# Four attention layers with relative positions, group norm and residual projection

A Trainium2 kernel in raw Bass, and a series of changes to it. Each change is traced through the code, then its result is given.

The kernel runs 96 units (four layers, two images, twelve heads), each as 18 key tiles of 128 keys against 2304 queries. PE computes score blocks into three PSUM banks, ScalarE applies Exp into a ring of three `probs` slots, and PE multiplies those by the values in `vu`, whose ones column yields the softmax denominator. The table from `schedule()` places the side work (group norm, projections, relative terms, row maxima) between score blocks, on three further PSUM banks. Queries, keys and relative terms are split into a float32r high part and a low remainder and pass through DRAM scratch, which SP stores and reloads into `image`, `moving`, `keys`, `mkeys` and `full`. Every order between engines and DMAs rests on hand-written semaphore waits.

## The inputs

The reference program's inputs, by name, type and shape:

~~~text
x: float32 [2, 48, 48, 192]
L0_conv_qkv_w: float32 [192, 576]
L0_conv_qkv_b: float32 [576]
L0_conv_proj_w: float32 [192, 192]
L0_conv_proj_b: float32 [192]
L0_conv_rel_pos_h: float32 [95, 16]
L0_conv_rel_pos_w: float32 [95, 16]
L1_conv_qkv_w: float32 [192, 576]
L1_conv_qkv_b: float32 [576]
L1_conv_proj_w: float32 [192, 192]
L1_conv_proj_b: float32 [192]
L1_conv_rel_pos_h: float32 [31, 16]
L1_conv_rel_pos_w: float32 [31, 16]
L2_conv_qkv_w: float32 [192, 576]
L2_conv_qkv_b: float32 [576]
L2_conv_proj_w: float32 [192, 192]
L2_conv_proj_b: float32 [192]
L2_conv_rel_pos_h: float32 [63, 16]
L2_conv_rel_pos_w: float32 [63, 16]
L3_conv_Wqkv: float32 [192, 576]
L3_conv_Wproj: float32 [192, 192]
L3_conv_bproj: float32 [192]
L3_conv_rel_pos_h: float32 [63, 16]
L3_conv_rel_pos_w: float32 [63, 16]
~~~

## The kernel

This version passes the check below.

~~~python
from contextlib import ExitStack
import concourse.bass as bass
from concourse import mybir
F32 = mybir.dt.float32
F32R = mybir.dt.float32r
I32 = mybir.dt.int32
ACT = mybir.ActivationFunctionType
ALU = mybir.AluOpType
AX = mybir.AxisListType
LAYERS, IMAGES, SIDE, CH, HEADS = 4, 2, 48, 192, 12
GROUPS, EPS = 32, 1e-5
DH = CH // HEADS
N = SIDE * SIDE
TOK = IMAGES * N
HALF = CH // 2
P = 128
STAGES = LAYERS * IMAGES
UNITS = STAGES * HEADS
THIRDS, WIDE = 3, 16
CHUNKS = 6
TILES = THIRDS * CHUNKS
BLK = 384
NB = N // BLK
QT = N // P
MAXB = 5
QCOL = N // 8
RING = 3
BANKS = 3
K_ROWS = 113
TBW = 2 * SIDE
KEEP = 4
ATTEND_AT = 2
SEED = 1597463007.0
def unit(u):
    s, h = divmod(u, HEADS)
    return s // IMAGES, s % IMAGES, h
def schedule():
    plan = {u: [[[] for _ in range(6)] for _ in range(TILES)] for u in range(-3, UNITS + 2)}
    first = [("gn", 0, 0), ("gn", 0, 1)] + [("qk", 0, m, g) for m in range(3) for g in range(NB)] \
        + [("v", 0, k) for k in range(QT // 2)]
    for k, item in enumerate(first):
        plan[-3][k // 2][k % 2].append(item)
    for u in range(-2, UNITS):
        for t in range(TILES):
            n, q = (u + 1, t + KEEP) if t < TILES - KEEP else (u + 2, t + KEEP - TILES)
            if 0 <= n < UNITS:
                for m in range(MAXB):
                    plan[u][t][m].append(("max", n, q, m))
            if t < 12 and u + 2 < UNITS:
                plan[u][t][5].append(("rel", u + 2, t))
        if 0 <= u + 1 < UNITS:
            plan[u][TILES - KEEP][ATTEND_AT].insert(0, ("mt", u + 1))
        s, j = divmod(u, HEADS)
        if u < 0:
            continue
        late = []
        if s >= 1 and j in (1, 2):
            late = [("fin", s - 1, 3 * (j - 1) + g, m) for g in range(3) for m in range(2)]
        elif s + 1 < STAGES and j == 3:
            late = [("gn", s + 1, 0), None, None, ("gn", s + 1, 1)]
        elif s + 1 < STAGES and 4 <= j < 7:
            late = [("qk", s + 1, j - 4, g) for g in range(NB)]
        elif s + 1 < STAGES and 7 <= j < 9:
            late = [("v", s + 1, k) for k in range(6 * (j - 7), min(6 * (j - 6), QT // 2))]
        for k, item in enumerate(late):
            if item:
                plan[u][12 + k][5].append(item)
    last = [("fin", STAGES - 1, g, m) for g in range(NB) for m in range(2)]
    for k, item in enumerate(last):
        plan[UNITS + 1][k][0].append(item)
    return plan
ON_ACT = ("rel", "mt", "qk")
def counts(plan):
    place, order, of = {}, [], {True: 0, False: 0}
    for u in sorted(plan):
        for t in range(TILES):
            for i in range(6):
                for item in plan[u][t][i]:
                    on_act = item[0] in ON_ACT
                    of[on_act] += 1
                    place[item] = (len(order), of[on_act])
                    order.append(item)
    return place, order
def build(nc, a):
    plan = schedule()
    place, order = counts(plan)
    with ExitStack() as ctx:
        def sb(name, shape, dt=F32):
            return ctx.enter_context(nc.sbuf_tensor(name, shape, dt))
        def sem(name):
            return ctx.enter_context(nc.semaphore(name))
        qk_dram = nc.dram_tensor("qk_scratch", (IMAGES, HEADS * 4 * DH, N), F32).ap()
        rel_dram = nc.dram_tensor("rel_scratch", (3, 4 * SIDE, N), F32).ap()
        ao_dram = nc.dram_tensor("attention_scratch", (CH, TOK), F32).ap()
        x_dram = nc.dram_tensor("x_scratch", (CH, TOK), F32).ap()
        rec_dram = nc.dram_tensor("inverse_scratch", (P, QT), F32).ap()
        probs = sb("probs", [P, RING, N])
        moving = sb("moving", [P, THIRDS, N], F32R)
        keys = sb("keys", [P, 2, N], F32R)
        hi = sb("hi", [P, 2, N], F32R)
        mkeys = sb("mkeys", [P, 2, N], F32R)
        full = sb("full", [P, N])
        image = sb("image", [P, N], F32R)
        vall = sb("vall", [P, IMAGES * QT, CH])
        vu = sb("vu", [P, 2, QT, 32])
        xb = sb("xb", [HALF, 2, N])
        back = sb("back", [P, 6 * BLK])
        aob = back[0:HALF, :].rearrange("p (r t n) -> p r t n", r=3, t=2)
        stage = back[:, 0:2 * BLK].rearrange("p (r n) -> p r n", r=2)
        split_hi = sb("split_hi", [P, 2, BLK], F32R)
        split_lo = back[:, 2 * BLK:4 * BLK].rearrange("p (r n) -> p r n", r=2)
        wqk = sb("wqk", [HALF, 2, 2 * CH])
        wv = sb("wv", [HALF, 2, CH])
        wproj = sb("wproj", [HALF, 2, CH])
        bqk = sb("bqk", [P, 3])
        bqks = sb("bqks", [P, 3])
        bv = sb("bv", [P, CH])
        bproj = sb("bproj", [HALF, 2])
        qkscale = sb("qkscale", [P, 1])
        hlmask = sb("hlmask", [P, 2])
        tab = sb("tab", [P, LAYERS, 2, TBW], F32R)
        ident = sb("ident", [P, P])
        gmat = sb("gmat", [HALF, HALF])
        mpart = sb("mpart", [P, 2, QT, MAXB])
        mcol = sb("mcol", [P, 2, QT])
        mrow = sb("mrow", [QT, P], F32R)
        oraw = sb("oraw", [P, 2, QCOL])
        rden = sb("rden", [P, 2 * QCOL])
        den = sb("den", [P, QT])
        rec = sb("rec", [P, QT])
        stats = sb("stats", [HALF, 2, NB, 6])
        mv = sb("mv", [HALF, 2, 2])
        gm = sb("gm", [HALF, 2])
        gt = sb("gt", [HALF, 2])
        gv = sb("gv", [HALF, 2])
        gr = sb("gr", [HALF, 2])
        gn = sb("gn", [HALF, 2])
        c_keys, c_max = probs[:, 0, :], probs[:, 1, :]
        c_tab = probs[:, 2, 0:LAYERS * 2 * TBW].rearrange("p (l d k) -> p l d k", l=LAYERS, d=2)
        c_tabl = probs[:, 2, 1024:1024 + LAYERS * 2 * TBW].rearrange("p (l d k) -> p l d k", l=LAYERS, d=2)
        work = ctx.enter_context(nc.psum_tensor("work", [P, 8, 512], F32))
        sums, score, aux = work[:, 0:2, :], work[:, 2:2 + BANKS, :], work[:, 5:5 + BANKS, :]
        const_in = sem("const_in")
        const_set = sem("const_set")
        pool_set = sem("pool_set")
        w_in = sem("w_in")
        wp_in = sem("wp_in")
        x_in = sem("x_in")
        x_stored = sem("x_stored")
        ao_in = [sem(f"ao_in_{k}") for k in range(3)]
        ao_stored = sem("ao_stored")
        qk_stored = [sem("qk_stored_0"), sem("qk_stored_1")]
        image_in = sem("image_in")
        fullq_in = sem("fullq_in")
        mkeys_in = [sem("mkeys_in_0"), sem("mkeys_in_1")]
        keys_in = [sem("keys_in_0"), sem("keys_in_1")]
        slot_in = [sem(f"slot_in_{k}") for k in range(THIRDS)]
        rel_hi_stored = sem("rel_hi_stored")
        rel_lo_stored = sem("rel_lo_stored")
        den_in = sem("den_in")
        rec_stored = sem("rec_stored")
        rden_in = sem("rden_in")
        score_filled = sem("score_filled")
        score_read = sem("score_read")
        attended = sem("attended")
        for_act = sem("aux_filled_for_act")
        for_dve = sem("aux_filled_for_dve")
        act_read = sem("aux_read_by_act")
        dve_read = sem("aux_read_by_dve")
        o_read = sem("o_read")
        hi_ready = sem("hi_ready")
        lo_ready = sem("lo_ready")
        mcol_ready = sem("mcol_ready")
        rec_ready = sem("rec_ready")
        o_ready = sem("o_ready")
        vu_ready = sem("vu_ready")
        qk_split = sem("qk_split")
        split_link = sem("split_link")
        gn_link = sem("gn_link")
        gn_ready = sem("gn_ready")
        xn_ready = sem("xn_ready")
        bias_ready = sem("bias_ready")
        def tile_of(ap, c, third):
            at = (third * CHUNKS + c) * P
            return ap[:, at:at + P]
        block = ctx.enter_context(nc.Block())
        @block.sync
        def _(sp):
            def x_of(s):
                l, b = divmod(s, IMAGES)
                src = a["x"] if l == 0 else x_dram
                return src[:, b * N:(b + 1) * N].rearrange("(t p) n -> p t n", t=2)
            def x_load(s):
                sp.dma_start(xb[:, :, :], x_of(s)).then_inc(x_in, 16)
            def x_store(s):
                sp.wait_ge(dve_read, place["fin", s, NB - 1, 1][1])
                dst = (x_dram if s + IMAGES < STAGES else a["out"])[:, (s % IMAGES) * N:(s % IMAGES + 1) * N]
                sp.dma_start(dst.rearrange("(t p) n -> p t n", t=2), xb[:, :, :]).then_inc(x_stored, 16)
            def weights(l):
                for dst, name in ((wqk[:, :, :], "wqk"), (wv[:, :, :], "wv"), (bqk[:, :], "bqk"), (bv[:, :], "bv")):
                    sp.dma_start(dst, a[name][l]).then_inc(w_in, 16)
            def proj_weights(l):
                for dst, name in ((wproj[:, :, :], "wproj"), (bproj[:, :], "bproj")):
                    sp.dma_start(dst, a[name][l]).then_inc(wp_in, 16)
            def q_rows(u, part=None):
                _, b, h = unit(u)
                rows = qk_dram[b, h * 64:h * 64 + 32, :]
                return rows if part is None else rows[part * DH:(part + 1) * DH]
            def k_rows(u):
                _, b, h = unit(u)
                return qk_dram[b, h * 64 + 32:h * 64 + 64, :]
            def stage_stored(s):
                for k in range(2):
                    sp.wait_ge(qk_stored[k], 32 * 9 * (s + 1))
            def image_load(u):
                if u % HEADS == 0:
                    stage_stored(u // HEADS)
                if u:
                    sp.wait_ge(for_act, place["rel", u - 1, 11][1])
                sp.dma_start(image[0:64, :].bitcast(F32), q_rows(u).unsqueeze(0).broadcast_to((2, 32, N)))\
                  .then_inc(image_in, 16)
            def fullq_load(u):
                if u:
                    sp.wait_ge(rel_lo_stored, 32 * u)
                for p in (48, 112):
                    sp.dma_start(full[p:p + DH, :], q_rows(u, 0)).then_inc(fullq_in, 16)
            def mkeys_load(u):
                if u >= 2:
                    sp.wait_ge(dve_read, place["max", u - 2, QT - 1, MAXB - 1][1])
                for part, p in ((0, 48), (1, 112)):
                    sp.dma_start(mkeys[p:p + DH, u % 2, :].bitcast(F32), k_rows(u)[part * DH:(part + 1) * DH])\
                      .then_inc(mkeys_in[u % 2], 16)
            def keys_load(u):
                if u >= 2:
                    sp.wait_ge(score_filled, 6 * TILES * (u - 1))
                for part in range(2):
                    src = k_rows(u)[part * DH:(part + 1) * DH]
                    sp.dma_start(keys[32 * part:32 * part + 32, u % 2, :].bitcast(F32),
                                 src.unsqueeze(0).broadcast_to((2, DH, N))).then_inc(keys_in[u % 2], 16)
            def row_load(u, c, third):
                sp.dma_start(moving[96:112, third, :].bitcast(F32), rel_dram[u % 3, 16 * c:16 * c + 16, :])\
                  .then_inc(slot_in[third], 16)
            def slot_load(u, third):
                if third == 0:
                    sp.wait_ge(act_read, place["mt", u][1])
                sp.dma_start(moving[0:64, third, :].bitcast(F32), q_rows(u).unsqueeze(0).broadcast_to((2, 32, N)))\
                  .then_inc(slot_in[third], 16)
                sp.dma_start(moving[64:96, third, :].bitcast(F32),
                             rel_dram[u % 3, 2 * SIDE + 32 * third:2 * SIDE + 32 * third + 32, :])\
                  .then_inc(slot_in[third], 16)
                row_load(u, 0, third)
                sp.dma_start(moving[112:113, third, :].bitcast(F32), mrow[:, :].bitcast(F32))\
                  .then_inc(slot_in[third], 16)
            def rel_store(u, src, part, signal):
                to = rel_dram[u % 3]
                rows = to[0:2 * SIDE].rearrange("(c x r) n -> c x r n", x=2, r=8)[:, part]
                cols = to[2 * SIDE:4 * SIDE].rearrange("(c x r) n -> c x r n", x=2, r=16)[:, part]
                sp.dma_start(rows, src[0:SIDE]).then_inc(signal, 16)
                sp.dma_start(cols, src[64:64 + SIDE]).then_inc(signal, 16)
            def den_load(u):
                sp.wait_ge(o_read, 2 * (u + 1))
                sp.dma_start(den[:, :], oraw[DH::32, :, :].rearrange("j s n -> j (s n)")).then_inc(den_in, 16)
            def rec_store(u):
                sp.wait_ge(rec_ready, u + 1)
                sp.dma_start(rec_dram, rec[:, :]).then_inc(rec_stored, 16)
            def rden_load(u):
                sp.wait_ge(rec_stored, 16 * (u + 1))
                if u:
                    sp.wait_ge(ao_stored, 64 * u)
                src = rec_dram.rearrange("(j x) n -> j (x n)", j=4)
                sp.dma_start(rden[:, :], src.unsqueeze(1).broadcast_to((4, 32, 2 * QCOL))).then_inc(rden_in, 16)
            def ao_store(u):
                _, b, h = unit(u)
                sp.wait_ge(o_ready, u + 1)
                to = ao_dram[h * DH:(h + 1) * DH, b * N:(b + 1) * N].rearrange("r (j n) -> r j n", j=4)
                for j in range(4):
                    sp.dma_start(to[:, j, :], rden[32 * j:32 * j + DH, :]).then_inc(ao_stored, 16)
            def ao_load(s, g):
                k = s * NB + g
                if g == 0:
                    sp.wait_ge(ao_stored, 64 * HEADS * (s + 1))
                    if s + 1 < STAGES or s:
                        stage_stored(min(s + 1, STAGES - 1))
                if g >= 3:
                    sp.wait_ge(for_dve, place["fin", s, g - 3, 1][1])
                sp.dma_start(aob[:, k % 3, :, :],
                             ao_dram[:, s % IMAGES * N + g * BLK:s % IMAGES * N + (g + 1) * BLK]
                             .rearrange("(t p) n -> p t n", t=2)).then_inc(ao_in[k % 3], 16)
            def qk_store(s, m, g):
                k = (s * 3 + m) * NB + g
                sp.wait_ge(qk_split, k + 1)
                to = qk_dram[s % IMAGES, m * 256:(m + 1) * 256, g * BLK:(g + 1) * BLK]\
                    .rearrange("(e x r) n -> e x r n", x=2, r=DH)
                for part, src in ((0, split_hi[:, k % 2, :].bitcast(F32)), (1, split_lo[:, k % 2, :])):
                    sp.dma_start(to[:, part], src).then_inc(qk_stored[k % 2], 16)
            for dst, name in ((c_keys, "key_onehot"), (c_max, "max_onehot"), (c_tab, "rel"), (ident[:, :], "ident"),
                              (gmat[:, :], "gmat"), (qkscale[:, :], "qkscale"), (hlmask[:, :], "hlmask")):
                sp.dma_start(dst, a[name]).then_inc(const_in, 16)
            x_load(0)
            weights(0)
            proj_weights(0)
            for m in range(3):
                for g in range(NB):
                    qk_store(0, m, g)
            sp.wait_ge(const_set, 5)
            sp.wait_ge(pool_set, 3)
            image_load(0)
            fullq_load(0)
            mkeys_load(0)
            mkeys_load(1)
            keys_load(0)
            keys_load(1)
            for u in range(-2, UNITS):
                s, j = divmod(u, HEADS) if u >= 0 else (-1, -1)
                if u >= 0 and u + 2 < UNITS:
                    mkeys_load(u + 2)
                if u >= 1 and u + 1 < UNITS:
                    keys_load(u + 1)
                if j == 0:
                    sp.wait_ge(for_dve, place["v", s, QT // 2 - 1][1])
                    x_load(s - 1 if s else 1)
                    if s % 2 and s + 1 < STAGES:
                        sp.wait_ge(dve_read, place["v", s, QT // 2 - 1][1])
                        weights((s + 1) // 2)
                if j == 5 and s % 2 == 0 and s:
                    sp.wait_ge(for_dve, place["fin", s - 1, NB - 1, 1][1])
                    sp.wait_ge(dve_read, place["fin", s - 1, NB - 1, 1][1])
                    proj_weights(s // 2)
                if j == 3 and s:
                    x_store(s - 1)
                if u == UNITS - 4:
                    sp.wait_ge(x_stored, 16 * (STAGES - 1))
                    x_load(STAGES - 1)
                for t in range(TILES):
                    if u >= 0:
                        sp.wait_ge(score_filled, 6 * (TILES * u + t + 1))
                    if u >= 0 and t + 3 < TILES:
                        row_load(u, (t + 3) // 3, t % 3)
                    if t == 1 and u >= 1:
                        den_load(u - 1)
                    if t == 5 and u >= 1:
                        rec_store(u - 1)
                    if t == 6 and u >= 1:
                        rden_load(u - 1)
                    if t == 9 and u >= 1:
                        ao_store(u - 1)
                    if t == 10 and s >= 1 and j == 1:
                        for g in range(3):
                            ao_load(s - 1, g)
                    if t == 10 and s >= 1 and j == 2:
                        for g in range(3, NB):
                            ao_load(s - 1, g)
                    if t == 12 and u + 3 < UNITS:
                        image_load(u + 3)
                    if t == 13 and 0 <= u + 1 < UNITS:
                        sp.wait_ge(rel_hi_stored, 32 * (u + 2))
                        sp.wait_ge(rel_lo_stored, 32 * (u + 2))
                    if t == 13 and u + 2 < UNITS:
                        sp.wait_ge(hi_ready, NB * (u + 3))
                        rel_store(u + 2, hi[:, (u + 2) % 2, :].bitcast(F32), 0, rel_hi_stored)
                    if t == 14 and u + 2 < UNITS:
                        sp.wait_ge(lo_ready, NB * (u + 3))
                        rel_store(u + 2, full[:, :], 1, rel_lo_stored)
                    if t == 17 and u + 3 < UNITS:
                        fullq_load(u + 3)
                    if t >= TILES - 3 and 0 <= u + 1 < UNITS:
                        slot_load(u + 1, t % 3)
                    if s + 1 < STAGES and 4 <= j < 7 and t >= 14:
                        qk_store(s + 1, j - 4, t - 14)
                    if s + 1 < STAGES and 5 <= j < 8 and t < 2:
                        qk_store(s + 1, j - 5, t + 4)
            den_load(UNITS - 1)
            rec_store(UNITS - 1)
            rden_load(UNITS - 1)
            ao_store(UNITS - 1)
            for g in range(NB):
                ao_load(STAGES - 1, g)
            x_store(STAGES - 1)
            sp.wait_ge(x_stored, 16 * STAGES)
        @block.gpsimd
        def _(pool):
            pool.memset(vu[:, :, :, DH:32], 0.0).then_inc(pool_set, 1)
            pool.wait_ge(pool_set, 1)
            pool.memset(vu[:, :, :, DH:DH + 1], 1.0).then_inc(pool_set, 1)
            pool.wait_ge(pool_set, 2)
            pool.memset(image[64:128, :].bitcast(F32), 0.0).then_inc(pool_set, 1)
            pool.wait_ge(pool_set, 3)
            def values(u):
                _, b, h = unit(u)
                if h == 0:
                    pool.wait_ge(dve_read, place["v", u // HEADS, QT // 2 - 1][1])
                if u >= 2:
                    pool.wait_ge(attended, TILES * (u - 1))
                pool.tensor_copy(vu[:, u % 2, :, 0:DH], vall[:, b * QT:(b + 1) * QT, h * DH:(h + 1) * DH])\
                    .then_inc(vu_ready, 1)
            def low(u, r):
                cols = slice(r * BLK, (r + 1) * BLK)
                pool.wait_ge(hi_ready, NB * u + r + 1)
                pool.tensor_tensor(full[:, cols], full[:, cols], hi[:, u % 2, cols].bitcast(F32), ALU.subtract)\
                    .then_inc(lo_ready, 1)
            def normalise(u):
                pool.wait_ge(rden_in, 16 * (u + 1))
                pool.tensor_tensor(rden[:, :], oraw[:, :, :].rearrange("p s n -> p (s n)"), rden[:, :], ALU.mult)\
                    .then_inc(o_ready, 1)
            def split(s, m, g):
                k = (s * 3 + m) * NB + g
                pool.wait_ge(act_read, place["qk", s, m, g][1])
                if k >= 2:
                    pool.wait_ge(qk_stored[k % 2], 32 * (k // 2))
                pool.tensor_copy(split_hi[:, k % 2, :], stage[:, k % 2, :]).then_inc(split_link, 1)
                pool.wait_ge(split_link, k + 1)
                pool.tensor_tensor(split_lo[:, k % 2, :], stage[:, k % 2, :], split_hi[:, k % 2, :].bitcast(F32),
                                   ALU.subtract).then_inc(qk_split, 1)
            for m in range(3):
                for g in range(NB):
                    split(0, m, g)
            for u in range(-2, UNITS):
                s, j = divmod(u, HEADS) if u >= 0 else (-1, -1)
                if 0 <= u + 1 < UNITS:
                    values(u + 1)
                if u >= 1:
                    normalise(u - 1)
                if u + 2 < UNITS:
                    for r in range(NB):
                        low(u + 2, r)
                if s + 1 < STAGES and 4 <= j < 7:
                    for g in range(NB):
                        split(s + 1, j - 4, g)
            normalise(UNITS - 1)
        @block.scalar
        def _(act):
            def rel_out(u, r, bank):
                if r == 0 and u:
                    act.wait_ge(rel_lo_stored, 32 * u)
                    act.wait_ge(hi_ready, NB * u)
                if r < 6:
                    to = full[0:SIDE, :].rearrange("p (s h w) -> p h s w", s=THIRDS, w=WIDE)[:, 8 * r:8 * r + 8]
                    act.activation(to, bank[0:SIDE, 0:BLK].rearrange("p (h s w) -> p h s w", s=THIRDS, w=WIDE), ACT.Copy)\
                       .then_inc(act_read, 1)
                else:
                    to = full[64:64 + SIDE, :].rearrange("p (s h w) -> p s h w", s=THIRDS, w=WIDE)
                    to = to[:, (r - 6) // 2, :, 8 * (r % 2):8 * (r % 2) + 8]
                    act.activation(to, bank[0:SIDE, 0:BLK].rearrange("p (w h) -> p h w", w=8), ACT.Copy)\
                       .then_inc(act_read, 1)
            def consume(item):
                n, count = place[item]
                bank = aux[:, n % BANKS, :]
                act.wait_ge(for_act, count)
                if item[0] == "rel":
                    rel_out(item[1], item[2], bank)
                elif item[0] == "mt":
                    u = item[1]
                    if u:
                        for third in range(THIRDS):
                            act.wait_ge(slot_in[third], 144 * u - 80)
                    act.activation(mrow[:, :], bank[0:QT, 0:P], ACT.Copy).then_inc(act_read, 1)
                else:
                    _, s, m, g = item
                    k = (s * 3 + m) * NB + g
                    if g == 0 and m == 0 and s % 2 == 0:
                        act.wait_ge(bias_ready, s // 2 + 1)
                    if s and m == 0 and g == 0:
                        if s >= 2:
                            act.wait_ge(for_dve, place["fin", s - 2, NB - 1, 1][1])
                    if k >= 2:
                        act.wait_ge(qk_split, k - 1)
                    act.activation(stage[:, k % 2, :], bank[:, 0:BLK], ACT.Identity, bias=bqks[:, m:m + 1],
                                   scale=qkscale[:, 0:1]).then_inc(act_read, 1)
            act.wait_ge(const_in, 16 * 7)
            for u in range(-3, UNITS + 2):
                for t in range(TILES):
                    for i in range(6):
                        if 0 <= u < UNITS:
                            tile = TILES * u + t
                            if i == 0 and tile >= RING:
                                act.wait_ge(attended, tile - RING + 1)
                            act.wait_ge(score_filled, 6 * tile + i + 1)
                            act.activation(probs[:, tile % RING, i * BLK:(i + 1) * BLK],
                                           score[:, (6 * tile + i) % BANKS, 0:BLK], ACT.Exp).then_inc(score_read, 1)
                        for item in plan[u][t][i]:
                            if item[0] in ON_ACT:
                                consume(item)
        @block.vector
        def _(dve):
            links = [0]
            def link(ins):
                links[0] += 1
                ins.then_inc(gn_link, 1)
                dve.wait_ge(gn_link, links[0])
            dve.wait_ge(const_in, 16 * 7)
            for b in range(2):
                dve.tensor_copy(keys[:, b, :], c_keys).then_inc(const_set, 1)
                dve.tensor_copy(mkeys[:, b, :], c_max).then_inc(const_set, 1)
            link(dve.tensor_copy(tab[:, :, :, :], c_tab))
            link(dve.tensor_tensor(c_tabl, c_tab, tab[:, :, :, :].bitcast(F32), ALU.subtract))
            link(dve.tensor_scalar(c_tabl, c_tabl, hlmask[:, 1:2], None, ALU.mult))
            dve.scalar_tensor_tensor(out=tab[:, :, :, :], in0=tab[:, :, :, :].bitcast(F32), scalar=hlmask[:, 0:1],
                                     in1=c_tabl, op0=ALU.mult, op1=ALU.add).then_inc(const_set, 1)
            dve.wait_ge(const_set, 5)
            def stat(s, k):
                m, g = k % 2, k // 2
                if s >= 2:
                    dve.wait_ge(dve_read, place["fin", s - 2, g, m][1])
                else:
                    dve.wait_ge(x_in, 16 * (s + 1))
                return dve.bn_stats(stats[:, m, g, :], xb[:, m, g * BLK:(g + 1) * BLK])
            def aggregate(s, last):
                link(last)
                if s % 2 == 0:
                    dve.wait_ge(w_in, 64 * (s // 2 + 1))
                    dve.tensor_scalar(bqks[:, :], bqk[:, :], qkscale[:, 0:1], None, ALU.mult).then_inc(bias_ready, 1)
                dve.bn_aggr(mv[:, 0, :], stats[:, 0, :, :])
                dve.bn_aggr(mv[:, 1, :], stats[:, 1, :, :]).then_inc(gn_ready, 1)
                dve.wait_ge(gn_ready, 2 * s + 1)
            def group_mean(s, bank):
                link(dve.tensor_copy(gm[:, :], bank[0:HALF, 0:2]))
                link(dve.tensor_tensor(gt[:, :], mv[:, :, 0], gm[:, :], ALU.subtract))
                link(dve.tensor_tensor(gt[:, :], gt[:, :], gt[:, :], ALU.mult))
                dve.tensor_tensor(gv[:, :], gt[:, :], mv[:, :, 1], ALU.add).then_inc(gn_ready, 1)
            def group_scale(bank):
                link(dve.tensor_scalar(gv[:, :], bank[0:HALF, 0:2], EPS, None, ALU.add))
                link(dve.tensor_scalar(gr[:, :].bitcast(I32), gv[:, :].bitcast(I32), -0.5, SEED, ALU.mult, ALU.add))
                for _ in range(4):
                    link(dve.tensor_tensor(gt[:, :], gr[:, :], gr[:, :], ALU.mult))
                    link(dve.tensor_tensor(gt[:, :], gt[:, :], gv[:, :], ALU.mult))
                    link(dve.tensor_scalar(gt[:, :], gt[:, :], -0.5, 1.5, ALU.mult, ALU.add))
                    link(dve.tensor_tensor(gr[:, :], gr[:, :], gt[:, :], ALU.mult))
                link(dve.scalar_tensor_tensor(out=gn[:, :], in0=gm[:, :], scalar=-1.0, in1=gr[:, :],
                                              op0=ALU.mult, op1=ALU.mult))
            def normalise(s, m):
                if s >= 2:
                    dve.wait_ge(x_stored, 16 * (s - 1))
                dve.tensor_scalar(xb[:, m, :], xb[:, m, :], gr[:, m:m + 1], gn[:, m:m + 1], ALU.mult, ALU.add)\
                    .then_inc(xn_ready, 1)
            def consume(item):
                n, count = place[item]
                bank = aux[:, n % BANKS, :]
                dve.wait_ge(for_dve, count)
                if item[0] == "max":
                    _, u, q, m = item
                    dve.tensor_reduce(mpart[:, u % 2, q, m:m + 1], bank[:, 0:min(512, N - 512 * m)], AX.X, ALU.max)\
                        .then_inc(dve_read, 1)
                elif item[0] == "fin":
                    _, s, g, m = item
                    if g == 0 and m == 0:
                        dve.wait_ge(x_in, 16 * (s + 3 if s + 1 < STAGES else STAGES + 2))
                    xs = xb[:, m, g * BLK:(g + 1) * BLK]
                    dve.scalar_tensor_tensor(out=xs, in0=bank[0:HALF, 0:BLK], scalar=bproj[:, m:m + 1], in1=xs,
                                             op0=ALU.add, op1=ALU.add).then_inc(dve_read, 1)
                elif item[0] == "gn":
                    if item[2] == 0:
                        group_mean(item[1], bank)
                        dve.sem_inc(dve_read, 1)
                    else:
                        group_scale(bank)
                        dve.sem_inc(dve_read, 1)
                else:
                    _, s, k = item
                    b = s % IMAGES
                    dve.tensor_tensor(vall[:, b * QT + 2 * k:b * QT + 2 * k + 2, :],
                                      bank[:, 0:BLK].rearrange("p (a c) -> p a c", a=2),
                                      bv[:, :].unsqueeze(1).broadcast_to((P, 2, CH)), ALU.add).then_inc(dve_read, 1)
            def sums_out(u):
                dve.wait_ge(attended, TILES * (u + 1))
                if u:
                    dve.wait_ge(o_ready, u)
                for part in range(2):
                    dve.tensor_copy(oraw[:, part, :], sums[:, part, 0:QCOL]).then_inc(o_read, 1)
            def invert(u):
                dve.wait_ge(den_in, 16 * (u + 1))
                dve.reciprocal(rec[:, :], den[:, :]).then_inc(rec_ready, 1)
            def high(u, r):
                cols = slice(r * BLK, (r + 1) * BLK)
                dve.wait_ge(act_read, place["rel", u, 7 + r // 2 * 2][1])
                if r == 0:
                    dve.wait_ge(fullq_in, 32 * (u + 1))
                    if u >= 2:
                        dve.wait_ge(rel_hi_stored, 32 * (u - 1))
                dve.tensor_copy(hi[:, u % 2, cols], full[:, cols]).then_inc(hi_ready, 1)
            def top(u):
                dve.wait_ge(dve_read, place["max", u, QT - 1, MAXB - 1][1])
                dve.tensor_reduce(mcol[:, u % 2, :], mpart[:, u % 2, :, :], AX.X, ALU.max, negate=True)\
                    .then_inc(mcol_ready, 1)
            for k in range(2 * NB):
                last = stat(0, k)
            aggregate(0, last)
            for u in range(-3, UNITS + 2):
                s, j = divmod(u, HEADS) if 0 <= u < UNITS else (-1, -1)
                for t in range(TILES):
                    for i in range(6):
                        if s + 1 < STAGES and j == 3:
                            if i == 1 and t < 12:
                                last = stat(s + 1, t)
                            if i == 0 and t == 12:
                                aggregate(s + 1, last)
                        for item in plan[u][t][i]:
                            if item[0] not in ON_ACT:
                                consume(item)
                            if item == ("gn", 0, 1):
                                normalise(0, 0)
                                normalise(0, 1)
                        if u >= 1 and (t, i) == (0, 4) and u <= UNITS:
                            sums_out(u - 1)
                        if u >= 1 and (t, i) == (4, 5) and u <= UNITS:
                            invert(u - 1)
                        if 8 <= t < 14 and i == 2 and -2 <= u and u + 2 < UNITS:
                            high(u + 2, t - 8)
                        if (t, i) == (TILES - KEEP - 1, 5) and 0 <= u + 1 < UNITS and u >= -1:
                            top(u + 1)
                        if s + 1 < STAGES and j == 4 and i == 3 and t in (1, 2):
                            normalise(s + 1, t - 1)
        @block.tensor
        def _(pe):
            pe.wait_ge(const_in, 16 * 7)
            pe.wait_ge(const_set, 5)
            pe.wait_ge(pool_set, 3)
            grid = image[:, :].rearrange("p (s h w) -> p s h w", s=THIRDS, w=WIDE)
            def fill(item):
                n, _ = place[item]
                bank = aux[:, n % BANKS, :]
                if n >= BANKS:
                    before = order[n - BANKS]
                    pe.wait_ge(act_read if before[0] in ON_ACT else dve_read, place[before][1])
                if item[0] == "max":
                    _, u, q, m = item
                    w = min(512, N - 512 * m)
                    if m == 0 and q % 3 == 0:
                        pe.wait_ge(hi_ready, NB * u + q // 3 + 1)
                    if m == 0 and q == 0:
                        pe.wait_ge(mkeys_in[u % 2], 32 * (u // 2 + 1))
                    pe.matmul(bank[:, 0:w], hi[:, u % 2, q * P:(q + 1) * P], mkeys[:, u % 2, 512 * m:512 * m + w],
                              start=True, stop=True).then_inc(for_dve, 1)
                elif item[0] == "rel":
                    _, u, r = item
                    layer = unit(u)[0]
                    if r == 0:
                        pe.wait_ge(image_in, 16 * (u + 1))
                    for i in range(8):
                        at = 8 * (r % 6) + i
                        d, query = (0, grid[:, :, at, :]) if r < 6 else (1, grid[:, at // WIDE, :, at % WIDE])
                        to = bank[0:SIDE, SIDE * i:SIDE * (i + 1)]
                        mm = pe.matmul(to.rearrange("p (s w) -> p s w", w=WIDE) if r < 6 else to,
                                       tab[:, layer, d, SIDE - 1 - at:2 * SIDE - 1 - at], query, start=True, stop=True)
                    mm.then_inc(for_act, 1)
                elif item[0] == "mt":
                    u = item[1]
                    pe.wait_ge(mcol_ready, u + 1)
                    pe.matmul(bank[0:QT, 0:P], mcol[:, u % 2, :], ident[:, :], start=True, stop=True)\
                      .then_inc(for_act, 1)
                elif item[0] == "gn":
                    _, s, second = item
                    pe.wait_ge(gn_ready, 2 * s + 1 + second)
                    pe.matmul(bank[0:HALF, 0:2], gmat[:, :], gv[:, :] if second else mv[:, :, 0],
                              start=True, stop=True).then_inc(for_dve, 1)
                elif item[0] == "qk":
                    _, s, m, g = item
                    if m == 0 and g == 0:
                        pe.wait_ge(xn_ready, 2 * (s + 1))
                        pe.wait_ge(w_in, 64 * (s // 2 + 1))
                    for t in range(2):
                        mm = pe.matmul(bank[:, 0:BLK], wqk[:, t, m * P:(m + 1) * P], xb[:, t, g * BLK:(g + 1) * BLK],
                                       start=(t == 0), stop=(t == 1))
                    mm.then_inc(for_act, 1)
                elif item[0] == "v":
                    _, s, k = item
                    for e in range(2):
                        c, third = divmod(2 * k + e, THIRDS)
                        for t in range(2):
                            mm = pe.matmul(bank[:, e * CH:(e + 1) * CH], tile_of(xb[:, t, :], c, third), wv[:, t, :],
                                           start=(t == 0), stop=(t == 1))
                    mm.then_inc(for_dve, 1)
                else:
                    _, s, g, m = item
                    k = s * NB + g
                    if m == 0:
                        pe.wait_ge(ao_in[k % 3], 16 * (k // 3 + 1))
                    if m == 0 and g == 0:
                        pe.wait_ge(wp_in, 32 * (s // 2 + 1))
                    for t in range(2):
                        mm = pe.matmul(bank[0:HALF, 0:BLK], wproj[:, t, m * HALF:(m + 1) * HALF], aob[:, k % 3, t, :],
                                       start=(t == 0), stop=(t == 1))
                    mm.then_inc(for_dve, 1)
            def attend(tile):
                u, t = divmod(tile, TILES)
                if t == 0:
                    pe.wait_ge(vu_ready, u + 1)
                    if u:
                        pe.wait_ge(o_read, 2 * u)
                pe.wait_ge(score_read, 6 * (tile + 1))
                for part in range(2):
                    for j in range(4):
                        at = (2 * j + part) * QCOL
                        mm = pe.matmul(sums[32 * j:32 * j + 32, part, 0:QCOL], vu[:, u % 2, t, :],
                                       probs[:, tile % RING, at:at + QCOL], start=(t == 0), stop=(t == TILES - 1))
                mm.then_inc(attended, 1)
            def scores(tile, i):
                u, t = divmod(tile, TILES)
                c, third = divmod(t, THIRDS)
                n = 6 * tile + i
                if t == 0 and i == 0:
                    pe.wait_ge(keys_in[u % 2], 32 * (u // 2 + 1))
                if i == 0:
                    pe.wait_ge(slot_in[third], 144 * u + 64 + 16 * c)
                if n >= BANKS:
                    pe.wait_ge(score_read, n - BANKS + 1)
                pe.matmul(score[:, n % BANKS, 0:BLK], tile_of(keys[0:K_ROWS, u % 2, :], c, third),
                          moving[0:K_ROWS, third, i * BLK:(i + 1) * BLK], start=True, stop=True)\
                  .then_inc(score_filled, 1)
            for u in range(-3, UNITS + 2):
                for t in range(TILES):
                    tile = TILES * u + t
                    for i in range(6):
                        if 0 <= u < UNITS:
                            scores(tile, i)
                        if i == ATTEND_AT and 0 < tile <= TILES * UNITS:
                            attend(tile - 1)
                        for item in plan[u][t][i]:
                            fill(item)
def kernel(**inputs):
    import numpy as np
    import concourse.bacc as bacc
    from concourse.bass_utils import run_bass_kernel_spmd
    names = [("L0_conv_", "qkv_w", "proj_w", "proj_b"), ("L1_conv_", "qkv_w", "proj_w", "proj_b"),
             ("L2_conv_", "qkv_w", "proj_w", "proj_b"), ("L3_conv_", "Wqkv", "Wproj", "bproj")]
    get = lambda n: np.asarray(inputs[n])
    wqkv = np.stack([get(p + q) for p, q, _, _ in names])
    wproj = np.stack([get(p + w) for p, _, w, _ in names])
    bproj = np.stack([get(p + v).reshape(2, HALF).T for p, _, _, v in names])
    bqkv = np.stack([get(p + "qkv_b") if p + "qkv_b" in inputs else np.zeros(3 * CH, np.float32)
                     for p, _, _, _ in names])
    chan = np.arange(2 * CH).reshape(2, HEADS, DH).transpose(1, 0, 2).reshape(2 * CH)
    halves = lambda w: w.reshape(LAYERS, 2, HALF, w.shape[-1]).transpose(0, 2, 1, 3)
    rel = np.zeros((P, LAYERS, 2, TBW), np.float32)
    for layer, (p, _, _, _) in enumerate(names):
        for d, name in enumerate(("rel_pos_h", "rel_pos_w")):
            r = get(p + name)
            take = np.minimum(np.arange(2 * SIDE - 2, -1, -1), r.shape[0] - 1)
            for part in range(4):
                rel[part * DH:(part + 1) * DH, layer, d, 0:2 * SIDE - 1] = r[take].T
    key = np.arange(N)
    krow = key % (SIDE * WIDE) // WIDE
    kcol = key // (SIDE * WIDE) * WIDE + key % WIDE
    max_onehot = np.zeros((P, N), np.float32)
    max_onehot[krow, key] = 1.0
    max_onehot[64 + kcol, key] = 1.0
    key_onehot = np.zeros((P, N), np.float32)
    for p in (64, 80):
        key_onehot[p + kcol % 16, key] = 1.0
    for p in (96, 104):
        key_onehot[p + krow % 8, key] = 1.0
    key_onehot[112] = 1.0
    per = CH // GROUPS
    ch = np.arange(HALF) // per
    gmat = (ch[:, None] == ch[None, :]).astype(np.float32) / np.float32(per)
    part = np.arange(P)
    hlmask = np.stack([part < 32, (part >= 32) & (part < 64)], axis=1).astype(np.float32)
    qkscale = np.where(part[:, None] % 32 < DH, 1.0, float(DH) ** -0.5).astype(np.float32)
    arrays = {
        "x": get("x").reshape(IMAGES, SIDE, THIRDS, WIDE, CH).transpose(4, 0, 2, 1, 3).reshape(CH, TOK),
        "wqk": halves(wqkv[:, :, chan]), "wv": halves(wqkv[:, :, 2 * CH:]), "wproj": halves(wproj),
        "bproj": bproj, "bqk": bqkv[:, chan].reshape(LAYERS, 3, P).transpose(0, 2, 1),
        "bv": np.repeat(bqkv[:, None, 2 * CH:], P, axis=1), "rel": rel, "max_onehot": max_onehot,
        "key_onehot": key_onehot, "ident": np.eye(P, dtype=np.float32), "gmat": gmat, "hlmask": hlmask,
        "qkscale": qkscale,
    }
    arrays = {n: np.ascontiguousarray(v) for n, v in arrays.items()}
    nc = bacc.Bacc("TRN2", target_bir_lowering=False, num_devices=1)
    a = {n: nc.dram_tensor(f"in_{n}", v.shape, mybir.dt.from_np(v.dtype), kind="ExternalInput").ap()
         for n, v in arrays.items()}
    a["out"] = nc.dram_tensor("out_x", (CH, TOK), F32, kind="ExternalOutput").ap()
    build(nc, a)
    r = run_bass_kernel_spmd(nc, [{f"in_{n}": v for n, v in arrays.items()}], core_ids=[0])
    out = r.results[0]["out_x"]
    out = out.reshape(CH, IMAGES, THIRDS, SIDE, WIDE).transpose(1, 3, 2, 4, 0)
    return np.ascontiguousarray(out).reshape(IMAGES, SIDE, SIDE, CH)
~~~

## The check

Each version is built for the chip and then run in the instruction-level simulator with its race detector on. The run must end, and the outputs must be finite and agree with the reference within bounds. A version can fail by a data race (a PSUM bank conflict among them), a semaphore race, a deadlock, NaN or inf, wrong values, a read of memory that it has not written, or a refusal by the build. The simulator fills memory that was never written with NaN and refuses most reads of bytes that still belong to an earlier tile.

## Change 1, to the kernel above

~~~diff
--- before.py
+++ after.py
@@ -242,6 +242,8 @@
                   .then_inc(slot_in[third], 16)
             def slot_load(u, third):
                 if third == 0:
+                    sp.wait_ge(rel_hi_stored, 32 * (u + 1))
+                    sp.wait_ge(rel_lo_stored, 32 * (u + 1))
                     sp.wait_ge(act_read, place["mt", u][1])
                 sp.dma_start(moving[0:64, third, :].bitcast(F32), q_rows(u).unsqueeze(0).broadcast_to((2, 32, N)))\
                   .then_inc(slot_in[third], 16)
@@ -352,9 +354,6 @@
                             ao_load(s - 1, g)
                     if t == 12 and u + 3 < UNITS:
                         image_load(u + 3)
-                    if t == 13 and 0 <= u + 1 < UNITS:
-                        sp.wait_ge(rel_hi_stored, 32 * (u + 2))
-                        sp.wait_ge(rel_lo_stored, 32 * (u + 2))
                     if t == 13 and u + 2 < UNITS:
                         sp.wait_ge(hi_ready, NB * (u + 3))
                         rel_store(u + 2, hi[:, (u + 2) % 2, :].bitcast(F32), 0, rel_hi_stored)
~~~

The change moves SP's waits on rel_hi_stored and rel_lo_stored from tile 13, ahead of rel_store, into slot_load for third 0. Two things are to be checked: whether 32 * (u + 1) on both semaphores proves unit u's stores landed once unit u + 1's stores are issued, and whether the wait in high on rel_hi_stored still proves that the store reading its half of hi has finished.

Each `rel_store` issues two DMAs of 16 on its signal. SP issues unit 0's pair on `rel_hi_stored` at u = -2, tile 13, and unit 1's pair at u = -1, tile 13, with no wait on that semaphore between them. At u = -1, tile 15, `slot_load(0, 0)` waits for 32 when four DMAs worth 64 have been issued on it. The Trainium skill's page "DMA: Bandwidth & Descriptors" says that a later DMA's early engine completions can fill an earlier one's count. On `rel_hi_stored` alone, unit 0's pair and unit 1's pair can each make up the 32, so the wait does not by itself prove `rel_dram[0]`, which `slot_load` reads, complete. The `rel_lo_stored` wait does hold, because `fullq_load(1)` saw 32 before unit 1's low pair was issued.

`high(2, 0)` waits for the same 32 before it overwrites `hi[:, 0]`, also with unit 1's pair issued, so it proves nothing either. It is met later: it first needs `fullq_in` at 96, which `fullq_load(2)` supplies at u = -1, tile 17, after `slot_load(0, 0)`.

Verdict: it fails with a semaphore race.

Result: the version failed with a semaphore race.

~~~text
SemaphoreRace: SP (I-156) waits for semaphore $122 rel_hi_stored >= 32, which can be met by SP (I-138) (incremented it to 16), SP (I-139) (incremented it to 32) and also by SP (I-149) (incremented it to 48), SP (I-150) (incremented it to 64): on hardware the wait may pass after either.
~~~

## Change 2, to the kernel above

~~~diff
--- before.py
+++ after.py
@@ -152,8 +152,8 @@
         qk_stored = [sem("qk_stored_0"), sem("qk_stored_1")]
         image_in = sem("image_in")
         fullq_in = sem("fullq_in")
-        mkeys_in = [sem("mkeys_in_0"), sem("mkeys_in_1")]
-        keys_in = [sem("keys_in_0"), sem("keys_in_1")]
+        mkeys_in = sem("mkeys_in")
+        keys_in = sem("keys_in")
         slot_in = [sem(f"slot_in_{k}") for k in range(THIRDS)]
         rel_hi_stored = sem("rel_hi_stored")
         rel_lo_stored = sem("rel_lo_stored")
@@ -229,19 +229,21 @@
                     sp.wait_ge(dve_read, place["max", u - 2, QT - 1, MAXB - 1][1])
                 for part, p in ((0, 48), (1, 112)):
                     sp.dma_start(mkeys[p:p + DH, u % 2, :].bitcast(F32), k_rows(u)[part * DH:(part + 1) * DH])\
-                      .then_inc(mkeys_in[u % 2], 16)
+                      .then_inc(mkeys_in, 16)
             def keys_load(u):
                 if u >= 2:
                     sp.wait_ge(score_filled, 6 * TILES * (u - 1))
                 for part in range(2):
                     src = k_rows(u)[part * DH:(part + 1) * DH]
                     sp.dma_start(keys[32 * part:32 * part + 32, u % 2, :].bitcast(F32),
-                                 src.unsqueeze(0).broadcast_to((2, DH, N))).then_inc(keys_in[u % 2], 16)
+                                 src.unsqueeze(0).broadcast_to((2, DH, N))).then_inc(keys_in, 16)
             def row_load(u, c, third):
                 sp.dma_start(moving[96:112, third, :].bitcast(F32), rel_dram[u % 3, 16 * c:16 * c + 16, :])\
                   .then_inc(slot_in[third], 16)
             def slot_load(u, third):
                 if third == 0:
+                    sp.wait_ge(rel_hi_stored, 32 * (u + 1))
+                    sp.wait_ge(rel_lo_stored, 32 * (u + 1))
                     sp.wait_ge(act_read, place["mt", u][1])
                 sp.dma_start(moving[0:64, third, :].bitcast(F32), q_rows(u).unsqueeze(0).broadcast_to((2, 32, N)))\
                   .then_inc(slot_in[third], 16)
@@ -352,9 +354,6 @@
                             ao_load(s - 1, g)
                     if t == 12 and u + 3 < UNITS:
                         image_load(u + 3)
-                    if t == 13 and 0 <= u + 1 < UNITS:
-                        sp.wait_ge(rel_hi_stored, 32 * (u + 2))
-                        sp.wait_ge(rel_lo_stored, 32 * (u + 2))
                     if t == 13 and u + 2 < UNITS:
                         sp.wait_ge(hi_ready, NB * (u + 3))
                         rel_store(u + 2, hi[:, (u + 2) % 2, :].bitcast(F32), 0, rel_hi_stored)
@@ -627,7 +626,7 @@
                     if m == 0 and q % 3 == 0:
                         pe.wait_ge(hi_ready, NB * u + q // 3 + 1)
                     if m == 0 and q == 0:
-                        pe.wait_ge(mkeys_in[u % 2], 32 * (u // 2 + 1))
+                        pe.wait_ge(mkeys_in, 32 * (u + 1))
                     pe.matmul(bank[:, 0:w], hi[:, u % 2, q * P:(q + 1) * P], mkeys[:, u % 2, 512 * m:512 * m + w],
                               start=True, stop=True).then_inc(for_dve, 1)
                 elif item[0] == "rel":
@@ -698,7 +697,7 @@
                 c, third = divmod(t, THIRDS)
                 n = 6 * tile + i
                 if t == 0 and i == 0:
-                    pe.wait_ge(keys_in[u % 2], 32 * (u // 2 + 1))
+                    pe.wait_ge(keys_in, 32 * (u + 1))
                 if i == 0:
                     pe.wait_ge(slot_in[third], 144 * u + 64 + 16 * c)
                 if n >= BANKS:
~~~

The change replaces the paired semaphores of mkeys_in and keys_in with one each, and moves the waits on rel_hi_stored and rel_lo_stored from tile 13 into slot_load. Two things are to be checked: whether 32 * (u + 1) on keys_in or mkeys_in proves unit u's loads landed, and whether the waits in slot_load prove unit u's rel_store landed with unit u + 1's already issued.

SP's prologue calls `mkeys_load(0)` and `mkeys_load(1)` back to back; neither waits, since both units are below 2. Each issues two DMAs of 16, so 64 can be in flight on the single `mkeys_in`. PE's first "max" fill, at u = -2, tile 14, waits for 32 * (0 + 1) = 32. The Trainium skill's DMA page says that DMAs sharing a semaphore mix their increments as engines finish. With 15 and 15 from unit 0 and 2 from unit 1 the wait passes, and the matmul reads `mkeys[:, 0]` before it has landed. `keys_load(0)` and `keys_load(1)` give `keys_in` the same fault at `scores(0, 0)`, which PE reaches later.

`slot_load(0, 0)` runs at u = -1, tile 15, after unit 1's `rel_store` at tile 13, so `rel_hi_stored` at 32 mixes two units as well: a second fault. It is met after the first. That `rel_store` waits for `hi_ready` at 12, and DVE reaches `high(1, 5)` only after consuming the "max" items that stand behind PE's `mkeys_in` wait.

Verdict: it fails with a semaphore race.

Result: the version failed with a semaphore race.

~~~text
SemaphoreRace: PE (I-56823) waits for semaphore $115 mkeys_in >= 32, which can be met by SP (I-127) (incremented it to 16), SP (I-128) (incremented it to 32) and also by SP (I-129) (incremented it to 48), SP (I-130) (incremented it to 64): on hardware the wait may pass after either.
~~~

## Change 3, to the kernel above

~~~diff
--- before.py
+++ after.py
@@ -735,8 +735,7 @@
         for d, name in enumerate(("rel_pos_h", "rel_pos_w")):
             r = get(p + name)
             take = np.minimum(np.arange(2 * SIDE - 2, -1, -1), r.shape[0] - 1)
-            for part in range(4):
-                rel[part * DH:(part + 1) * DH, layer, d, 0:2 * SIDE - 1] = r[take].T
+            rel[0:64, layer, d, 0:2 * SIDE - 1] = np.repeat(r[take].T, 4, axis=0)
     key = np.arange(N)
     krow = key % (SIDE * WIDE) // WIDE
     kcol = key // (SIDE * WIDE) * WIDE + key % WIDE
@@ -744,16 +743,15 @@
     max_onehot[krow, key] = 1.0
     max_onehot[64 + kcol, key] = 1.0
     key_onehot = np.zeros((P, N), np.float32)
-    for p in (64, 80):
-        key_onehot[p + kcol % 16, key] = 1.0
-    for p in (96, 104):
-        key_onehot[p + krow % 8, key] = 1.0
+    for part in range(2):
+        key_onehot[64 + 2 * (kcol % 16) + part, key] = 1.0
+        key_onehot[96 + 2 * (krow % 8) + part, key] = 1.0
     key_onehot[112] = 1.0
     per = CH // GROUPS
     ch = np.arange(HALF) // per
     gmat = (ch[:, None] == ch[None, :]).astype(np.float32) / np.float32(per)
     part = np.arange(P)
-    hlmask = np.stack([part < 32, (part >= 32) & (part < 64)], axis=1).astype(np.float32)
+    hlmask = np.stack([(part < 64) & (part % 2 == 0), (part < 64) & (part % 2 == 1)], axis=1).astype(np.float32)
     qkscale = np.where(part[:, None] % 32 < DH, 1.0, float(DH) ** -0.5).astype(np.float32)
     arrays = {
         "x": get("x").reshape(IMAGES, SIDE, THIRDS, WIDE, CH).transpose(4, 0, 2, 1, 3).reshape(CH, TOK),
~~~

The change interleaves the parts row by row in the host arrays rel, key_onehot and hlmask, where they were laid out in blocks. Two things are to be checked: whether the rows of tab agree in channel and part with the rows image_load puts into image[0:64], and whether key_onehot's rows 64 to 111 agree with the row order rel_store writes to rel_dram.

`qk_store` writes each 32-row group of `qk_dram` as 16 high rows, then 16 low rows, and `image_load` broadcasts a head's 32 query rows twice into `image[0:64]`. Image row p therefore holds channel p % 16. `np.repeat(r[take].T, 4, axis=0)` puts channel p // 4 in row p of `rel`, and so of `tab`. The two agree only at rows 0, 21, 42 and 63. The other 60 rows of the "rel" matmul multiply a query channel by another channel's table entry, so the relative terms are wrong.

`rel_store` writes `rel_dram` in blocks: 16 high then 16 low rows per third of columns, and 8 high then 8 low per chunk of rows. `slot_load` copies these in order, so `moving` rows 64 to 79 are high columns 0 to 15 of the third. The new `key_onehot` marks row 64 + 2 * (kcol % 16) + part. A key in column 3 selects rows 70 and 71, the high terms of columns 6 and 7, where its own terms lie in rows 67 and 83. Rows 96 to 111 go wrong likewise. The scores that reach Exp, and hence the output, are wrong.

Verdict: it gives wrong values.

Result: the version gave wrong values.

~~~text
output 0 (2, 48, 48, 192): relative error 1.130e+00 (under 2e-2 is asked for); farthest at (0, 19, 8, 160): -21.760517120361328 for 22.71714973449707
~~~

## Change 4, to the kernel above

~~~diff
--- before.py
+++ after.py
@@ -242,6 +242,8 @@
                   .then_inc(slot_in[third], 16)
             def slot_load(u, third):
                 if third == 0:
+                    sp.wait_ge(rel_hi_stored, 32 * (u + 1))
+                    sp.wait_ge(rel_lo_stored, 32 * (u + 1))
                     sp.wait_ge(act_read, place["mt", u][1])
                 sp.dma_start(moving[0:64, third, :].bitcast(F32), q_rows(u).unsqueeze(0).broadcast_to((2, 32, N)))\
                   .then_inc(slot_in[third], 16)
~~~

The change adds waits on rel_hi_stored and rel_lo_stored at 32 * (u + 1) to slot_load for third 0, and keeps the waits at tile 13. Two things are to be checked: whether the stores that bring both semaphores to that value are always issued before SP reaches slot_load, and whether the tile 13 waits still separate one unit's rel_store from the next on each semaphore.

`slot_load(v, 0)` is called at u = v - 1, tile 15. Unit v's `rel_store` calls come one iteration earlier, at u = v - 2, tiles 13 and 14, and each issues two DMAs of 16 on its own semaphore. Units 0 to v thus supply exactly 32 * (v + 1) on `rel_hi_stored` and on `rel_lo_stored`. For v = 0 the stores fall at u = -2, the first iteration. Every increment that the new waits need is issued before SP reaches them, so they cannot block for good.

At tile 13 of iteration u, SP waits for 32 * (u + 2) on both semaphores before it issues unit u + 2's stores. Only units 0 to u + 1 have been issued by then, totalling exactly that value, so all of them must have landed. With v = u + 1 this is the same 32 * (v + 1) that `slot_load` asks for two tiles later. The counts only rise, so the new waits find a value reached before unit v + 1's DMAs existed; those increments cannot stand in for unit v's, and the order of everything else is unchanged.

Verdict: it passes the check.

Result: the version passed the check.
